# A change to a kernel

A Trainium2 kernel in raw Bass. Each change is traced through the code before it is run; then its result is given, and at the end why.

## The inputs

From the reference program:

~~~python
kernel_name = 'mk_flamingo_gated_d2_seqx_r8_798c54'
~~~

The reference program's inputs, by name, type and shape:

~~~text
x: float32 [4, 256, 256]
ctx_1024: float32 [4, 256, 128]
g_xattn: float32 [2]
g_ffn: float32 [2]
L0_xattn_in_proj_w: float32 [256, 128]
L0_xattn_conv_w: float32 [256, 1, 4]
L0_xattn_conv_b: float32 [256]
L0_xattn_x_proj_w: float32 [40, 256]
L0_xattn_dt_proj_w: float32 [256, 8]
L0_xattn_dt_proj_b: float32 [256]
L0_xattn_A_log: float32 [256, 16]
L0_xattn_D: float32 [256]
L0_ffn_gate_w: float32 [256, 768]
L0_ffn_up_w: float32 [256, 768]
L0_ffn_down_w: float32 [768, 256]
L0_ffn_gate_scale: float32 [768]
L0_ffn_up_scale: float32 [768]
L0_ffn_down_scale: float32 [256]
L1_xattn_Wq: float32 [256, 256]
L1_xattn_bq: float32 [256]
L1_xattn_Wk: float32 [128, 256]
L1_xattn_bk: float32 [256]
L1_xattn_Wv: float32 [128, 256]
L1_xattn_bv: float32 [256]
L1_xattn_Wkv_dca: float32 [128, 512]
L1_xattn_bkv_dca: float32 [512]
L1_xattn_qn_w: float32 [16]
L1_xattn_qn_b: float32 [16]
L1_xattn_kn_w: float32 [16]
L1_xattn_kn_b: float32 [16]
L1_xattn_kn_dca_w: float32 [16]
L1_xattn_kn_dca_b: float32 [16]
L1_xattn_Wo: float32 [256, 256]
L1_xattn_bo: float32 [256]
L1_ffn_gate_w: float32 [8, 256]
L1_ffn_router_bias: float32 [8]
L1_ffn_W1: float32 [8, 256, 176]
L1_ffn_W3: float32 [8, 256, 176]
L1_ffn_W2: float32 [8, 176, 256]
L1_ffn_sw1: float32 [352, 256]
L1_ffn_sw3: float32 [352, 256]
L1_ffn_sw2: float32 [256, 352]
~~~

## The kernel

This version passes the check below. Parts that the changes do not touch are left out, as marked.

~~~python
from contextlib import ExitStack
import concourse.bass as bass
from concourse import mybir
P = 128
ALU = mybir.AluOpType
ACT = mybir.ActivationFunctionType
F32 = mybir.dt.float32
F32R = mybir.dt.float32r
F8 = mybir.dt.float8e4
U32 = mybir.dt.uint32
AX_X = mybir.AxisListType.X
B, L, D, DC = 4, 256, 256, 128
T2 = L // P
K2 = D // P
NS, DTR, TAPS = 16, 8, 4
FF = 768
MF = FF // P
# ... lines 18 to 20 left out
E, INTER, SHARED = 8, 176, 352
HID = E * INTER + SHARED
MM = -(-HID // P)
MG = E * INTER // P
HP = H // 2
# ... lines 26 to 30 left out
R_DS, R_BQ, R_BO, R_QW, R_QB, R_RB, R_KW, R_KB, R_G, R_KM, R_TR = 0, 256, 512, 768, 784, 800, 808, 840, 872, 876, 884
R_N = R_TR + E * E
PER = dict(
# ... lines 34 to 39 left out
    gu=MF, g_tanh=MF, g_a=MF, h_ff=MF, down=1, dsc=1, x2=1,
# ... lines 41 to 43 left out
    bstat=4, bvar=1, brstd=1, bxh=2, bT_ps=1, bT=1, b_hi=1, b_lo=1, xc=1,
# ... lines 45 to 48 left out
def build(nc, x, ctxT, w_in, w_xp, w_dt, w_gu, w_dn, w_q, w_kv, w_kvd, w_o, w_gate, w13, w2, kvb, vecs, rows, gsel, cst, out):
    with ExitStack() as es:
# ... lines 51 to 69 left out
        wo = sb("wo", [P, K2, D])
        wgate = sb("wgate", [P, K2, E])
        w13_hi = sb("w13_hi", [P, MM, K2, 2, P], F32R)
        w13_lo = sb("w13_lo", [P, MM, K2, 2, P], F32R)
# ... lines 74 to 92 left out
        cv = sb("cv", [P, 2, L])
        u2 = sb("u2", [P, 2, L])
# ... lines 95 to 106 left out
        xa = sb("xa", [P, T2, D])
        ctxR = sb("ctxR", [DC, 3, P])
        xb = sb("xb", [P, T2, D])
        work = sb("work", [P, 10, L])
        xh = sb("xh", [P, T2, D])
# ... lines 112 to 125 left out
        kT = sb("kT", [P, HP, L], F32R)
        qT = sb("qT", [P, HP, L], F32R)
# ... lines 128 to 134 left out
        gT = sb("gT", [2 * E, L], F32R)
        xc = sb("xc", [P, T2, D])
        bw = sb("bw", [P, 5, L])
        bxh = bw[:, 0:2, :]
        rk = bw[:, 4, :].rearrange("p (a t f) -> p a t f", a=2, t=T2)
        bst = sb("bst", [P, T2, 6])
        bmv = sb("bmv", [P, T2, 2])
        bv = sb("bv", [P, T2])
        br = sb("br", [P, T2])
# ... lines 144 to 147 left out
        RAW = 4
# ... lines 149 to 151 left out
        sem = {name: es.enter_context(nc.semaphore(name)) for name in PER}
        once = {name: es.enter_context(nc.semaphore(name)) for name in ONCE}
        raw_in = [es.enter_context(nc.semaphore(f"raw_in{i}")) for i in range(RAW)]
# ... lines 155 to 158 left out
        def at(name, b, n):
# ... lines 160 to 166 stand in the diff
            eng.wait_ge(raw_in[i % RAW], 16 * (i // RAW + 1))
        cident = cv[:, 0, 0:P + BCR]
        EARLY = [(vec[:, :], vecs), (row[:, :], rows), (win[:, :], w_in), (wxp[:, :, :], w_xp), (cident, cst),
                 (du[:, 0, :], w_dt), (hb[0:2 * E].rearrange("p a b c -> p (a b c)")[:, 0:MG * P], gsel)]
        LATER = [(kv_bias[:, :, :], kvb), (wkv[:, :], w_kv), (wkvd[:, :], w_kvd), (wq[:, :, :], w_q),
                 (wgate[:, :, :], w_gate), (wo[:, :, :], w_o), (w2s[:, :, :], w2)]
# ... lines 173 to 176 left out
        def raw(i):
# ... lines 178 to 189 stand in the diff
            return [2, 4, 5], 6, [(bw[:, 0, :], bw[:, 1, :], bw[:, 2, :]), (work[:, 0, :], work[:, 1, :], work[:, 2, :])]
        def together(*parts):
            steps = [[next(p), i, p] for i, p in enumerate(parts)]
            while steps:
                step = min(steps, key=lambda s: s[:2])
                step[0] = next(step[2], None)
# ... lines 196 to 205 left out
        def _(sp):
            def load_ctx(b):
                sp.dma_start(ctx[:, :], ctxT[b]).then_inc(ctx_in, 16)
            def load_x(b):
                sp.dma_start(xin[:, :, :], x[b].rearrange("(t p) d -> p t d", p=P)).then_inc(x_in, 16)
            def load_ctxR(b):
                sp.dma_start(ctxR[:, 0, :], ctxT[b, :, 0:P]).then_inc(ctxR_in, 16)
                sp.dma_start(ctxR[:, 1, 0:MAIN - P], ctxT[b, :, P:MAIN]).then_inc(ctxR_in, 16)
                sp.dma_start(ctxR[:, 2, MAIN - P:P], ctxT[b, :, MAIN:L]).then_inc(ctxR_in, 16)
# ... lines 215 to 229 stand in the diff
                yield T["xproj"]
                if b + 1 < B:
                    sp.wait_ge(*at("xi", b, 1))
                    load_ctx(b + 1)
                yield T["y"]
                if b + 1 < B:
                    sp.wait_ge(*at("x1", b, 1))
                    load_x(b + 1)
            def keys(b):
                yield T["kT"]
                if b + 1 < B:
                    sp.wait_ge(*at("kv_ps", b, 1))
                    load_ctxR(b + 1)
            def attention(b):
                yield T["wo"]
            def mixture(b):
                yield T["out"]
                sp.wait_ge(*at("xo", b, 1))
                sp.dma_start(out[b].rearrange("(t p) d -> p t d", p=P), xo[:, :, :]).then_inc(stored, 16)
            load_ctx(0)
            for dst, src in EARLY:
                sp.dma_start(dst, src).then_inc(once["early"], 16)
            load_x(0)
            sp.wait_ge(once["zeros_set"], ZEROED)
            load_ctxR(0)
            schedule(mamba, keys, attention, mixture, weights)
            sp.wait_ge(stored, 16 * B)
        @block.gpsimd
        def _(g):
# ... lines 259 to 271 left out
                g.tensor_scalar(vsth[1][:, h, 2 * HD + 1:2 * HD + 2], vec[:, V_MM + 1:V_MM + 2], 1.0, 0.0, ALU.mult, ALU.add).then_inc(once["pool_step"], 1)
# ... lines 273 to 307 stand in the diff
        @block.scalar
        def _(a):
            a.wait_ge(once["early"], 16 * len(EARLY))
            al = vec[:, V_AL:V_AL + 2 * NS].rearrange("p (a n) -> p a n", a=2)
            a.activation(negA[:, :, :], al, ACT.Exp).then_inc(once["act_step"], 1)
            a.activation(tg[:, :], row[:, R_G:R_G + 4], ACT.Tanh).then_inc(once["act_step"], 1)
            a.activation(identR[:, :], cident[:, 0:P], ACT.Copy).then_inc(once["ident_r"], 1)
            a.activation(selBC, cident[0:2 * BCR, P:P + BCR], ACT.Copy).then_inc(once["ident_r"], 1)
            a.activation(gselR, hb[0:2 * E].rearrange("p a b c -> p (a b c)")[:, 0:MG * P].rearrange("p (m c) -> p m c", m=MG), ACT.Copy).then_inc(once["ident_r"], 1)
            a.activation(wdt_hi[64:XR], du[64:XR, 0, :], ACT.Copy).then_inc(once["wdt_part"], 1)
# ... lines 318 to 336 stand in the diff
                    a.activation(sp_x[:, e, :], ps[:, 1, e * L:e * L + L], ACT.Abs, bias=vec[:, V_DTB + e:V_DTB + e + 1]).then_inc(sem["sp_abs"], 1)
                a.wait_ge(*at("sp_abs", b, 2))
                a.activation(sp_x, sp_x, ACT.Exp, scale=-1.0).then_inc(sem["sp_t"], 1)
                a.wait_ge(*at("sp_t", b, 1))
# ... lines 341 to 347 stand in the diff
                    a.activation(cs[:, n % 2, :], ps[:, 0, L:2 * L], ACT.Copy).then_inc(sem["c_sb"], 1)
                    if n >= 2:
                        a.wait_ge(*at("h", b, n - 1))
# ... lines 351 to 382 stand in the diff
                            a.wait_ge(*at("pv", b, h - 3))
                        slot = work[:, 2 * (h % 4):2 * (h % 4) + 2, :].rearrange("p a b -> p (a b)")
                        a.activation(slot, ps[:, 4 + h % 2, :], ACT.Exp).then_inc(sem["prob"], 1)
                    if h >= 3 and h % 2:
                        j = (h - 3) // 2
                        a.wait_ge(*at("pv", b, 2 * j + 2))
# ... lines 389 to 395 stand in the diff
                yield T["bln"]
# ... lines 397 to 403 stand in the diff
                a.activation(bT[:, :, :], b3x, ACT.Copy).then_inc(sem["bT"], 1)
                a.activation(bhi[:, :, :], b3x, ACT.Copy).then_inc(sem["b_hi"], 1)
# ... lines 406 to 416 stand in the diff
                    a.activation(temps[m % len(temps)][0], ps[:, hidden_banks[m % len(hidden_banks)], 0:L], ACT.Tanh, scale=0.5).then_inc(sem["m_tanh"], 1)
            schedule(mamba, keys, attention, mixture, weights)
        @block.vector
        def _(v):
# ... lines 421 to 435 left out
            setup(v.tensor_scalar(halfgs[:, :], vec[:, V_GS:V_GS + MF], 0.5, None, ALU.mult))
            setup(v.tensor_tensor(gsu[:, :], halfgs[:, :], vec[:, V_US:V_US + MF], ALU.mult))
            setup(v.tensor_scalar(dsb, dsb, tg[:, 2:3], None, ALU.mult))
            setup(v.tensor_scalar(gbo, gbo, tg[:, 1:2], None, ALU.mult))
            setup(v.tensor_scalar(qwb, qwb, HD ** -0.5, None, ALU.mult))
# ... lines 441 to 449 stand in the diff
                    v.tensor_scalar(f8[:, 1, :], r, 240.0, 0.5, ALU.max, ALU.mult, saturate=False).then_inc(once["q_big"], 1)
                    v.tensor_scalar(f8[:, 2, :], r, -240.0, 0.5, ALU.min, ALU.mult, saturate=False).then_inc(once["q_big"], 1)
                    v.wait_ge(once["q_big"], 2 * i + 2)
                    v.wait_ge(once["q_clip"], i + 1)
                    v.scalar_tensor_tensor(qtmp, f8[:, 1, :], 2.0, f8[:, 0, :], ALU.mult, ALU.add).then_inc(once["q_sum"], 1)
                    v.wait_ge(once["q_sum"], i + 1)
                    dst = wgu[:, c].rearrange("p k w c -> p (k w c)") if kind == "gu" else wdn[:, 2 * c:2 * c + 2, :].rearrange("p a b -> p (a b)")
                    v.scalar_tensor_tensor(dst, f8[:, 2, :], 2.0, qtmp, ALU.mult, ALU.add).then_inc(once["q_out"], 1)
# ... lines 458 to 464 left out
                for i, w in enumerate(wide_w):
                    heads = w.shape[1]
# ... lines 467 to 473 left out
                    v.tensor_tensor(w, w, mean.rearrange("p (h a) -> p h a", a=1).to_broadcast([P, heads, HD]), ALU.subtract).then_inc(once["centred"], 1)
            def mamba(b):
# ... lines 476 to 480 left out
                for t in range(T2):
# ... lines 482 to 487 stand in the diff
                v.wait_ge(*at("xpad", b, 1))
                v.wait_ge(*at("conv_tanh", b, 0))
                for k in range(TAPS):
                    for e in range(2):
# ... lines 492 to 494 left out
                        if k == 0:
                            i = v.tensor_scalar(cv[:, e, :], xpad[:, e, 0:L], w, vec[:, V_CB + e:V_CB + e + 1], ALU.mult, ALU.add)
                        else:
                            i = v.scalar_tensor_tensor(cv[:, e, :], xpad[:, e, k:k + L], w, cv[:, e, :], ALU.mult, ALU.add)
                        i.then_inc(sem["conv" if k == TAPS - 1 else "conv_step"], 1)
# ... lines 500 to 520 stand in the diff
                v.wait_ge(*at("sp_step", b, 1))
                v.tensor_tensor(sp_q, sp_q, sp_x, ALU.mult).then_inc(sem["sp_step"], 1)
                v.wait_ge(*at("sp_step", b, 3))
# ... lines 524 to 529 stand in the diff
                v.wait_ge(*at("sp_step", b, 6))
# ... lines 531 to 533 left out
                v.scalar_tensor_tensor(du[:, :, :], dt_sb[:, :, :], 0.5, u2[:, :, :], ALU.mult, ALU.mult).then_inc(sem["du"], 1)
# ... lines 535 to 548 left out
                v.wait_ge(*at("y_red", b, NS))
                for e in range(2):
# ... lines 551 to 566 stand in the diff
                v.tensor_tensor(qk[:, :, :, :], qk[:, :, :, :], w, ALU.mult).then_inc(sem[last], 1)
                v.wait_ge(*at(last, b, 1))
# ... lines 569 to 575 stand in the diff
                    return kv_bias[:, i:i + n, :].rearrange("p t (h c) -> p t h c", h=H)
                def by_token(c0):
                    return row[:, c0:c0 + T2 * HD].rearrange("p (t a c) -> p t a c", t=T2, a=1).to_broadcast([P, T2, H, HD])
                v.tensor_tensor(qk[:, :, :, :], kv[:, :, :, 0:HD], bias(0, 2), ALU.add).then_inc(sem["kv"], 1)
                v.tensor_tensor(vsth[0][:, :, 0:HD], kv[:, 0, :, HD:], bias(2, 1)[:, 0], ALU.add).then_inc(sem["vst"], 1)
# ... lines 581 to 595 stand in the diff
                    v.bn_stats(part[:, t, :], src[:, t, :]).then_inc(sem[stat], 1)
                v.wait_ge(*at(stat, b, 4 * i + 2))
                for t in range(T2):
# ... lines 599 to 604 stand in the diff
            def attention(b):
                a_norm = ((lst, lmv, lv, lr), ("lstat", "lvar", "lrstd", "xh"))
                def by_head(i):
# ... lines 608 to 625 stand in the diff
                v.wait_ge(*at("dsc", b, 1))
                v.wait_ge(*at("xc", b, 0))
# ... lines 628 to 634 stand in the diff
                yield T["q"]
                v.wait_ge(*at("q_ps", b, 1))
# ... lines 637 to 649 stand in the diff
                    mh = mx[:, t, 4 * hg:4 * hg + 4, :].rearrange("p (a b) w -> p b a w", b=2)
# ... lines 651 to 656 left out
                v.tensor_copy(ms[:, :, :, :, 0], mx[:, :, :, :]).then_inc(sem["mstack"], 1)
# ... lines 658 to 664 stand in the diff
                        v.wait_ge(*at("ctok", b, j))
# ... lines 666 to 669 left out
                    v.wait_ge(*at("o_step", b, 2 * j + 2))
# ... lines 671 to 688 stand in the diff
                    k_ += 1
# ... lines 690 to 693 left out
                router(v.tensor_scalar(score, rt[:, 0], 0.5, 0.5, ALU.mult, ALU.add))
# ... lines 695 to 708 left out
                router(v.tensor_scalar(rs[:, :], rs[:, :], 1e-12, None, ALU.max))
                router(v.reciprocal(rs[:, :], rs[:, :]))
                router(v.tensor_tensor(rt[:, 5], rt[:, 4], rs[:, :].rearrange("p (t a) -> p t a", a=1).to_broadcast([P, T2, E]), ALU.mult))
                v.tensor_copy(gst[:, :, 0:E], rt[:, 5]).then_inc(sem["gates"], 1)
                v.wait_ge(*at("gates", b, 1))
# ... lines 714 to 720 stand in the diff
# ... lines 721 to 726 left out
                    if m < MG:
# ... lines 728 to 734 stand in the diff
                            v.wait_ge(*at("y2_part", b, m - 1))
                        v.tensor_tensor(hg, t2, ps[:, gate_bank, 0:L], ALU.mult).then_inc(sem["hg"], 1)
                    else:
# ... lines 738 to 744 stand in the diff
            schedule(mamba, keys, attention, mixture, weights)
        @block.tensor
        def _(pe):
            def transposes(src, dst, id_):
                for i in range(2):
                    for k in range(2):
                        last = pe.transpose(dst(i, k), src[:, i, k * P:k * P + P], id_)
                return last
            def mamba(b):
# ... lines 754 to 773 left out
                def spread(n):
# ... lines 775 to 777 left out
                    for w in range(2):
                        r = w * NS + n
# ... lines 780 to 793 stand in the diff
                        mm = pe.transpose(ps[:, 0, t * D + e * P:t * D + e * P + P], cv[:, e, t * P:t * P + P], ident)
                mm.then_inc(sem["yT"], 1)
            def stack_transposes(t, done):
                for j in range(HP):
                    src = st[:, t, 2 * j:2 * j + 2, :].rearrange("p h c -> p (h c)")
                    mm = pe.transpose(psR[:, 6 - 2 * t + j // 4, (j % 4) * P:(j % 4) * P + P], src, identR[:, :])
                mm.then_inc(sem[done], 1)
            def keys(b):
                yield T["kv"]
                pe.wait_ge(ctxR_in, b * 48 + 48)
                pe.wait_ge(*at("x3", b, 0))
# ... lines 805 to 810 left out
                pe.wait_ge(*at("kstack", b, 5))
# ... lines 812 to 815 left out
            def xh_transposes(b, i):
                pe.wait_ge(*at("xh", b, 2 * i + 2))
                for t in range(T2):
                    for k in range(K2):
                        mm = pe.transpose(b7x[:, k, t * P:t * P + P], xh[:, t, k * P:k * P + P], ident)
                mm.then_inc(sem["xT_ps"], 1)
            def attention(b):
# ... lines 823 to 829 stand in the diff
                        mm = pe.matmul(ps[:, 7, t * D:t * D + D], work[:, 4 + m, t * P:t * P + P], wdn[:, m, :],
                                       start=(m == 0 and t == 0), stop=(m == MF - 1), skip_group_check=True)
                    if m == MF - 1:
                        mm.then_inc(sem["down"], 1)
                if b == 0:
# ... lines 835 to 840 stand in the diff
# ... lines 841 to 845 left out
                    mm.then_inc(sem["gu"], 1)
                    if m >= 2:
                        down(m - 2)
# ... lines 849 to 857 stand in the diff
                        mm = pe.matmul(ps[:, 4, t * D:t * D + D], xT[:, k, t * P:t * P + P], wq[:, k, :], start=(k == 0), stop=(k == K2 - 1))
                mm.then_inc(sem["q_ps"], 1)
                yield T["qT"]
                pe.wait_ge(*at("q_hi2", b, 1))
                pe.wait_ge(*at("qstack", b, 4))
# ... lines 863 to 866 left out
                for i in range(8):
                    yield T["scores"] + DT["scores"] * i
                    t, hg = i // 4, i % 4
                    if i == 0:
                        pe.wait_ge(*at("qT", b, 2))
                    if i >= 2:
                        pe.wait_ge(*at("mx", b, 2 * (i - 1)))
                    for h in range(4):
                        hh = 4 * hg + h
# ... lines 876 to 882 stand in the diff
                for h in range(H + 3):
                    yield T["heads"] + DT["heads"] * h
                    if h == 0:
                        pe.wait_ge(*at("qT", b, 4))
# ... lines 887 to 908 left out
                yield T["wo"]
                pe.wait_ge(*at("ctok", b, HP))
                for t in range(T2):
# ... lines 912 to 917 stand in the diff
                        mm = pe.matmul(ps[:, 5, t * D:t * D + D], xT[:, k, t * P:t * P + P], wo[:, k, :], start=(k == 0), stop=(k == K2 - 1))
                mm.then_inc(sem["wo_ps"], 1)
            def mixture(b):
                yield T["bxT"]
                pe.wait_ge(*at("xo", b, 0))
                pe.wait_ge(*at("bxh", b, 2))
                for t in range(T2):
# ... lines 925 to 941 stand in the diff
                    pe.wait_ge(once["raw_lo"], MM)
                hidden_banks, gate_bank, temps = place(b)
                def second(m):
# ... lines 945 to 948 left out
                    mm.then_inc(sem["y2" if m == MM - 1 else "y2_part"], 1)
                for m in range(MM):
# ... lines 951 to 954 left out
                    for w in range(2):
                        o = ps[:, hidden_bank, w * L:w * L + L]
                        for k in range(K2):
                            pe.matmul(o, w13_hi[:, m, k, w, :], bhi[:, k, :], start=(k == 0), stop=False)
                            pe.matmul(o, w13_hi[:, m, k, w, :], blo[:, k, :], start=False, stop=False)
                            mm = pe.matmul(o, w13_lo[:, m, k, w, :], bhi[:, k, :], start=False, stop=(k == K2 - 1))
                    mm.then_inc(sem["h13"], 1)
# ... lines 962 to 968 stand in the diff
                            pe.wait_ge(*at("hg", b, m))
                        pe.matmul(ps[:, gate_bank, 0:L], gselR[:, m, :], gT[:, :], start=True, stop=True).then_inc(sem["gate"], 1)
                yield T["out"]
                second(MM - 2)
                second(MM - 1)
# ... lines 974 to 979 left out
def kernel(**inputs):
# ... lines 981 to 995 left out
    gu = np.stack([by_k(f["gate_w"]), by_k(f["up_w"])], 2)
    gu = gu.reshape(P, K2, 2, MF, P).transpose(0, 3, 1, 2, 4).reshape(P, MF, 512)
# ... lines 998 to 1001 left out
    w13 = np.stack([by_k(w1), by_k(w3)], 2).reshape(P, K2, 2, MM, P).transpose(0, 3, 1, 2, 4).reshape(P, MM, 512)
    def heads(k, v):
# ... lines 1004 to 1063 left out
~~~

## The check

Each version is built for the chip and then run in the instruction-level simulator with its race detector on. The run must end, and the outputs must be finite and agree with the reference within bounds. A version can fail by a data race, a semaphore race, a deadlock, NaN or inf, wrong values, a read of memory that it has not written, or a refusal by the build. The simulator fills memory that was never written with NaN and refuses most reads of bytes that still belong to an earlier tile.

## Change 1, to the kernel above

~~~diff
--- before.py
+++ after.py
@@ -160,7 +160,7 @@
             return sem[name], b * PER[name] + n + 1
         def bank(i, w=512, n=1):
             return ps[:, i:i + n, :].rearrange("p a b -> p (a b)")[:, 0:w]
-        chunks = [("gu", m) for m in range(MF)] + [("dn", c) for c in range(3)] + [("w13", m) for m in range(MM)]
+        chunks = [("w13", m) for m in range(MM)] + [("gu", m) for m in range(MF)] + [("dn", c) for c in range(3)]
         block = es.enter_context(nc.Block())
         QUANT = MF + 3
         def chunk_in(eng, i):
@@ -178,12 +178,14 @@
             return work[:, 2 * (i % RAW):2 * (i % RAW) + 2, :].rearrange("p a b -> p (a b)")
         def bankR(i, w, n):
             return psR[:, i:i + n, :].rearrange("p a b -> p (a b)")[:, 0:w]
-        T = dict(ln0=0, xT0=3, ffn=5, down=16, x2=18, q=21, qT=34, scores=36, m=47, heads=50, wo=76,
-                 kv=81, kstack=93, kT=95,
-                 bln=0.5, bxT=5, router=7, moe=20, out=97, quant=1, raw=26)
-        T.update({"in": 1, "xproj": 9, "dt": 12, "scan": 22, "y": 97})
-        DT = dict(ffn=1.8, scores=1.2, heads=1.3, moe=5.2, gate=2.6, scan=4.6, quant=2.2, raw=1.8)
-        EARLIER = 2.3
+        T = dict(ln0=0, xT0=3, ffn=5.5, down=17, x2=19, xT1=23, q=26, q2=34, qT=37.5, scores=40.5, m=54, heads=57.5, wo=83, x3=86,
+                 kv=87, k2=97, kT=101.5,
+                 bln=0.8, bxT=4, router=7, gT=10.5, moe=13, out=99,
+                 conv=3, u=7.5, xproj=9, dt=12, softplus=14, scan=22, y=101,
+                 quant=24, raw=1)
+        T["in"] = 1
+        DT = dict(ffn=1.8, scores=1.5, heads=1.35, moe=6, scan=4.8, quant=5, raw=1.5)
+        AFTER = 1
         def place(b):
             if b < B - 1:
                 return [2], 2, [(bw[:, 0, :], bw[:, 1, :], bw[:, 2, :])]
@@ -215,15 +217,15 @@
             def weights():
                 yield T["in"] - 1
                 for i, (kind, c) in enumerate(chunks):
-                    if i == QUANT + 2:
+                    if i == MM + 1:
                         for dst, src in LATER:
                             sp.dma_start(dst, src).then_inc(once["later"], 16)
                     if RAW <= i:
-                        if i - RAW < QUANT:
-                            sp.wait_ge(once["q_clip"], i - RAW + 1)
-                            sp.wait_ge(once["q_big"], 2 * (i - RAW + 1))
+                        if i - RAW < MM:
+                            sp.wait_ge(once["raw_lo"], i - RAW + 1)
                         else:
-                            sp.wait_ge(once["raw_lo"], i - RAW - QUANT + 1)
+                            sp.wait_ge(once["q_clip"], i - RAW - MM + 1)
+                            sp.wait_ge(once["q_big"], 2 * (i - RAW - MM + 1))
                     src = w_gu[:, c] if kind == "gu" else w_dn[:, 512 * c:512 * c + 512] if kind == "dn" else w13[:, c]
                     sp.dma_start(raw(i), src).then_inc(raw_in[i % RAW], 16)
             def mamba(b):
@@ -273,35 +275,34 @@
             def weights():
                 for m in range(MM):
                     yield T["raw"] + DT["raw"] * m
-                    i = QUANT + m
                     g.wait_ge(once["raw_hi"], m + 1)
-                    g.tensor_tensor(w13_lo[:, m].rearrange("p k w c -> p (k w c)"), raw(i),
+                    g.tensor_tensor(w13_lo[:, m].rearrange("p k w c -> p (k w c)"), raw(m),
                                     w13_hi[:, m].rearrange("p k w c -> p (k w c)").bitcast(F32), ALU.subtract).then_inc(once["raw_lo"], 1)
             def mamba(b):
-                yield T["in"]
+                yield T["conv"]
                 g.wait_ge(*at("zvar", b, 1))
                 g.tensor_tensor(zr[:, :], zv[:, :], mhalf[:, 0:T2], ALU.pow).then_inc(sem["zrstd"], 1)
                 for n in range(NS):
-                    yield T["scan"] + DT["scan"] * n
+                    yield T["scan"] + DT["scan"] * n + AFTER
                     g.wait_ge(*at("h", b, n + 1))
                     g.wait_ge(*at("c_sb", b, n + 1))
                     hn = hb[:, n % 3]
                     cb = cs[:, n % 2, :].rearrange("p (a l) -> p a l", a=1).to_broadcast([P, 2, L])
                     g.tensor_tensor(hn, hn, cb, ALU.mult).then_inc(sem["p"], 1)
             def keys(b):
-                yield T["kv"]
+                yield T["k2"] - 5.5
                 g.wait_ge(*at("kvar", b, 1))
                 g.tensor_tensor(hs[:, 3, :], hs[:, 2, :], mhalf[:, :], ALU.pow).then_inc(sem["krstd"], 1)
             def attention(b):
                 for i, key in enumerate(("ln0", "x2")):
-                    yield T[key]
+                    yield T[key] + AFTER
                     g.wait_ge(*at("lvar", b, i + 1))
                     g.tensor_tensor(lr[:, :], lv[:, :], mhalf[:, 0:T2], ALU.pow).then_inc(sem["lrstd"], 1)
-                yield T["q"]
+                yield T["q2"] - 5.5
                 g.wait_ge(*at("qvar", b, 1))
                 g.tensor_tensor(hs[:, 3, :], hs[:, 2, :], mhalf[:, :], ALU.pow).then_inc(sem["qrstd"], 1)
             def mixture(b):
-                yield T["bln"]
+                yield T["bln"] + AFTER
                 g.wait_ge(*at("bvar", b, 1))
                 g.tensor_tensor(br[:, :], bv[:, :], mhalf[:, 0:T2], ALU.pow).then_inc(sem["brstd"], 1)
             schedule(mamba, keys, attention, mixture, weights)
@@ -318,19 +319,19 @@
             def weights():
                 for m in range(MM):
                     yield T["raw"] + DT["raw"] * m
-                    chunk_in(a, QUANT + m)
-                    a.activation(w13_hi[:, m].rearrange("p k w c -> p (k w c)"), raw(QUANT + m), ACT.Copy).then_inc(once["raw_hi"], 1)
+                    chunk_in(a, m)
+                    a.activation(w13_hi[:, m].rearrange("p k w c -> p (k w c)"), raw(m), ACT.Copy).then_inc(once["raw_hi"], 1)
             def mamba(b):
-                yield T["in"]
+                yield T["u"] - AFTER
+                a.wait_ge(*at("conv", b, 2))
+                a.activation(u2[:, :, :], cv[:, :, :], ACT.Tanh, scale=0.5).then_inc(sem["conv_tanh"], 1)
                 a.wait_ge(*at("zhat", b, 2))
                 a.wait_ge(*at("y_red", b, 0))
                 a.activation(zt[:, :, :], zh[:, :, :], ACT.Tanh, scale=0.5).then_inc(sem["ztanh"], 1)
-                a.wait_ge(*at("conv", b, 2))
-                a.activation(u2[:, :, :], cv[:, :, :], ACT.Tanh, scale=0.5).then_inc(sem["conv_tanh"], 1)
-                yield T["xproj"]
+                yield T["xproj"] + AFTER
                 a.wait_ge(*at("xdbl", b, 1))
                 a.activation(stack[0:XR, :], ps[0:XR, 0, 0:L], ACT.Copy, scale=0.5).then_inc(sem["bc_hi"], 1)
-                yield T["dt"]
+                yield T["dt"] + AFTER
                 a.wait_ge(*at("dt_pre", b, 1))
                 a.wait_ge(*at("y_red", b, 0))
                 for e in range(2):
@@ -341,7 +342,7 @@
                 a.activation(sp_l, sp_x, ACT.Ln, bias=1.0).then_inc(sem["sp_ln"], 1)
                 a.wait_ge(*at("dt", b, 1))
                 for n in range(NS):
-                    yield T["scan"] + DT["scan"] * n
+                    yield T["scan"] + DT["scan"] * n - AFTER
                     a.wait_ge(*at("bc", b, n + 1))
                     if n >= 2:
                         a.wait_ge(*at("p", b, n - 1))
@@ -351,32 +352,32 @@
                     for e in range(2):
                         a.activation(dA[:, n % 2, e, 1:L], dt_sb[:, e, 1:L], ACT.Exp, scale=negA[:, e, n:n + 1]).then_inc(sem["dA"], 1)
             def keys(b):
-                yield T["kT"]
+                yield T["kT"] + AFTER
                 for t in range(T2):
                     a.wait_ge(*at("kT_ps", b, t + 1))
                     a.activation(kT[:, :, t * P:t * P + P], bankR(6 - 2 * t, 1024, 2).rearrange("p (j c) -> p j c", j=HP), ACT.Copy).then_inc(sem["kT"], 1)
             def attention(b):
-                yield T["xT0"]
+                yield T["xT0"] + AFTER
                 a.wait_ge(*at("xT_ps", b, 1))
                 a.activation(xhi[:, :, :], b7x, ACT.Copy).then_inc(sem["x_hi"], 1)
                 for m in range(MF):
-                    yield T["ffn"] + DT["ffn"] * m
+                    yield T["ffn"] + DT["ffn"] * m + AFTER
                     a.wait_ge(*at("gu", b, m + 1))
                     if m >= 2:
                         a.wait_ge(*at("g_a", b, m - 1))
                     a.activation(work[:, m % 2, :], ps[:, 4 + m % 3, 0:L], ACT.Tanh, scale=halfgs[:, m:m + 1]).then_inc(sem["g_tanh"], 1)
-                yield T["x2"]
+                yield T["xT1"] + AFTER / 2
                 a.wait_ge(*at("xT_ps", b, 2))
                 a.activation(xT[:, :, :], b7x, ACT.Copy).then_inc(sem["xT"], 1)
                 for r in range(2):
-                    yield T["m"] if r else T["qT"]
+                    yield (T["m"] if r else T["qT"]) + AFTER
                     for t in range(T2):
                         a.wait_ge(*at("qT_ps", b, 2 * r + t + 1))
                         if r:
                             a.wait_ge(*at("s_ps", b, 8))
                         a.activation(qT[:, :, t * P:t * P + P], bankR(6 - 2 * t, 1024, 2).rearrange("p (j c) -> p j c", j=HP), ACT.Copy).then_inc(sem["qT"], 1)
                 for h in range(H + 2):
-                    yield T["heads"] + DT["heads"] * h
+                    yield T["heads"] + DT["heads"] * h + AFTER / 2
                     if h < H:
                         a.wait_ge(*at("st_ps", b, h + 1))
                         if h >= 4:
@@ -389,7 +390,7 @@
                         if j >= 2:
                             a.wait_ge(*at("oT_ps", b, j - 1))
                         a.activation(work[:, 8 + j % 2, :], ps[:, 6 + j % 2, 0:L], ACT.Copy).then_inc(sem["o_sb"], 1)
-                yield T["wo"]
+                yield T["wo"] + AFTER
                 a.wait_ge(*at("cT_ps", b, 1))
                 a.activation(xT[:, :, :], ps[:, 4, :].rearrange("p (k c) -> p k c", k=K2), ACT.Copy).then_inc(sem["cT"], 1)
             def mixture(b):
@@ -397,7 +398,7 @@
                 a.wait_ge(*at("x3", b, 1))
                 a.wait_ge(*at("xo", b, 0))
                 a.activation(xc[:, :, :], xb[:, :, :], ACT.Copy).then_inc(sem["xc"], 1)
-                yield T["bxT"]
+                yield T["bxT"] + AFTER
                 if b:
                     a.wait_ge(stored, b * 16)
                 a.wait_ge(*at("bT_ps", b, 1))
@@ -406,11 +407,12 @@
                 yield T["router"]
                 a.wait_ge(*at("lg", b, 1))
                 a.activation(rt[:, 0], ps[:, 2, 0:T2 * E].rearrange("p (t e) -> p t e", t=T2), ACT.Tanh, scale=0.5).then_inc(sem["lg_tanh"], 1)
+                yield T["gT"] + AFTER
                 a.wait_ge(*at("gT_ps", b, 1))
                 a.activation(gT[:, :], psR[0:2 * E, 2, 0:L], ACT.Copy).then_inc(sem["gT"], 1)
                 hidden_banks, gate_bank, temps = place(b)
                 for m in range(MM):
-                    yield T["moe"] + DT["moe"] * m
+                    yield T["moe"] + DT["moe"] * m + AFTER
                     a.wait_ge(*at("h13", b, m + 1))
                     if m >= len(temps):
                         a.wait_ge(*at("m_a", b, m - len(temps) + 1))
@@ -441,9 +443,9 @@
             def weights():
                 for i in range(QUANT):
                     yield T["quant"] + DT["quant"] * i
-                    kind, c = chunks[i]
-                    chunk_in(v, i)
-                    r = raw(i)
+                    kind, c = chunks[MM + i]
+                    chunk_in(v, MM + i)
+                    r = raw(MM + i)
                     if i:
                         v.wait_ge(once["q_out"], i)
                     v.tensor_scalar(f8[:, 0, :], r, 240.0, -240.0, ALU.min, ALU.max, saturate=False).then_inc(once["q_clip"], 1)
@@ -482,6 +484,7 @@
                     v.bn_aggr(zmv[:, t, :], zst[:, t, :]).then_inc(sem["zstat"], 1)
                 v.wait_ge(*at("zstat", b, 4))
                 v.tensor_scalar(zv[:, :], zmv[:, :, 1], LN_EPS, None, ALU.add).then_inc(sem["zvar"], 1)
+                yield T["conv"]
                 v.wait_ge(*at("xi", b, 1))
                 v.wait_ge(*at("p", b, 0))
                 v.tensor_copy(xpad[:, :, TAPS - 1:], ps[:, 0, :].rearrange("p (e l) -> p e l", e=2)).then_inc(sem["xpad"], 1)
@@ -500,21 +503,23 @@
                 v.wait_ge(*at("zrstd", b, 1))
                 for t in range(T2):
                     v.tensor_scalar(zh[:, t, :], xin[:, t, :], zmv[:, t, 0:1], zr[:, t:t + 1], ALU.subtract, ALU.mult).then_inc(sem["zhat"], 1)
+                yield T["u"]
                 v.wait_ge(*at("conv_tanh", b, 1))
                 v.scalar_tensor_tensor(u2[:, :, :], u2[:, :, :], 1.0, cv[:, :, :], ALU.add, ALU.mult).then_inc(sem["u"], 1)
                 v.wait_ge(*at("ztanh", b, 1))
                 v.scalar_tensor_tensor(zg[:, :, :], zt[:, :, :], 1.0, zh[:, :, :], ALU.add, ALU.mult).then_inc(sem["zg"], 1)
-                yield T["xproj"]
+                yield T["xproj"] + 2 * AFTER
                 v.wait_ge(*at("bc_hi", b, 1))
                 for r in (BCR, 3 * BCR):
                     hi = stack[r:min(r + BCR, XR), :]
                     v.scalar_tensor_tensor(hi, ps[r:min(r + BCR, XR), 0, 0:L], 0.5, hi.bitcast(F32), ALU.mult, ALU.subtract).then_inc(sem["bc_lo"], 1)
-                yield T["dt"]
+                yield T["softplus"]
                 v.wait_ge(*at("dt_pre", b, 1))
                 v.wait_ge(*at("zg", b, 1))
                 v.wait_ge(*at("sp_abs", b, 2))
                 for e in range(2):
                     v.tensor_scalar(sp_r[:, e, :], ps[:, 1, e * L:e * L + L], vec[:, V_DTB + e:V_DTB + e + 1], 0.0, ALU.add, ALU.max).then_inc(sem["sp_relu"], 1)
+                yield T["softplus"] + AFTER
                 v.wait_ge(*at("sp_t", b, 1))
                 v.tensor_scalar(sp_q, sp_x, -0.25, 1.0 / 3.0, ALU.mult, ALU.add).then_inc(sem["sp_step"], 1)
                 v.tensor_scalar(sp_m, sp_x, 1.0 / 32.0, None, ALU.is_lt).then_inc(sem["sp_step"], 1)
@@ -524,6 +529,7 @@
                 v.scalar_tensor_tensor(sp_q, sp_q, -0.5, sp_x, ALU.add, ALU.mult).then_inc(sem["sp_step"], 1)
                 v.wait_ge(*at("sp_step", b, 4))
                 v.scalar_tensor_tensor(sp_q, sp_q, 1.0, sp_x, ALU.add, ALU.mult).then_inc(sem["sp_step"], 1)
+                yield T["softplus"] + 3 * AFTER
                 v.wait_ge(*at("sp_step", b, 5))
                 v.wait_ge(*at("sp_ln", b, 1))
                 v.copy_predicated(sp_l, sp_m, sp_q).then_inc(sem["sp_step"], 1)
@@ -551,16 +557,18 @@
                     v.scalar_tensor_tensor(cv[:, e, :], u2[:, e, :], halfD[:, e:e + 1], ps[:, 1, e * L:e * L + L], ALU.mult, ALU.add).then_inc(sem["ys"], 1)
                 v.wait_ge(*at("ys", b, 2))
                 v.tensor_tensor(cv[:, :, :], cv[:, :, :], zg[:, :, :], ALU.mult).then_inc(sem["yz"], 1)
+                yield T["y"] + 2 * AFTER
                 v.wait_ge(*at("yT", b, 1))
                 v.wait_ge(*at("x2", b, 0))
                 v.scalar_tensor_tensor(xa[:, :, :], ps[:, 0, :].rearrange("p (t d) -> p t d", t=T2), tgh[:, :], xin[:, :, :], ALU.mult, ALU.add).then_inc(sem["x1"], 1)
-            def head_norm(b, w, bias, step, var, rstd, last):
+            def head_norm(b, key, w, bias, step, var, rstd, last):
                 ssq, ve, rs_ = hs[:, 1, :], hs[:, 2, :], hs[:, 3, :]
                 v.tensor_tensor(sq, qk[:, :, :, :], qk[:, :, :, :], ALU.mult).then_inc(sem[step], 1)
                 v.wait_ge(*at(step, b, 1))
                 v.tensor_reduce(ssq, sq, AX_X, ALU.add).then_inc(sem[step], 1)
                 v.wait_ge(*at(step, b, 2))
                 v.tensor_scalar(ve, ssq, 1.0 / HD, QK_EPS, ALU.mult, ALU.add).then_inc(sem[var], 1)
+                yield key
                 v.wait_ge(*at(rstd, b, 1))
                 v.tensor_tensor(qk[:, :, :, :], qk[:, :, :, :], rs_.rearrange("p (t h a) -> p t h a", t=T2, a=1).to_broadcast([P, T2, H, HD]), ALU.mult).then_inc(sem[step], 1)
                 v.wait_ge(*at(step, b, 3))
@@ -569,7 +577,7 @@
                 v.tensor_tensor(qk[:, :, :, :], qk[:, :, :, :], bias, ALU.add).then_inc(sem[last], 1)
                 v.wait_ge(*at(last, b, 2))
             def keys(b):
-                yield T["kv"]
+                yield T["kv"] + AFTER
                 v.wait_ge(*at("kv_ps", b, 1))
                 kv = ps[:, 4:6, :].rearrange("p t (h c) -> p t h c", h=H)
                 def bias(i, n):
@@ -581,15 +589,14 @@
                 for i, c in ((0, 0), (1, HD + 1)):
                     v.scalar_tensor_tensor(vsth[1][:, :, c:c + HD], kv[:, 1, :, HD:], vec[:, V_MM + i:V_MM + i + 1], bias(3 + i, 1)[:, 0], ALU.mult, ALU.add).then_inc(sem["vst"], 1)
                 v.wait_ge(*at("kv", b, 1))
-                head_norm(b, by_token(R_KW), by_token(R_KB), "kstep", "kvar", "krstd", "kstack")
-                yield T["kstack"]
+                yield from head_norm(b, T["k2"], by_token(R_KW), by_token(R_KB), "kstep", "kvar", "krstd", "kstack")
                 v.tensor_copy(st[:, :, :, 0:HD], qk[:, :, :, :]).then_inc(sem["kstack"], 1)
                 v.tensor_copy(st[:, :, :, 2 * HD:3 * HD], qk[:, :, :, :]).then_inc(sem["kstack"], 1)
                 km = row[:, R_KM:R_KM + T2 * 4].rearrange("p (t a c) -> p t a c", t=T2, a=1).to_broadcast([P, T2, H, 4])
                 v.tensor_copy(st[:, :, :, 3 * HD:3 * HD + 4], km).then_inc(sem["k_m"], 1)
                 v.wait_ge(*at("kstack", b, 3))
                 v.tensor_tensor(st[:, :, :, HD:2 * HD], qk[:, :, :, :], st[:, :, :, 0:HD].bitcast(F32), ALU.subtract).then_inc(sem["kstack"], 1)
-            def layer_norm(b, i, src, dst, stats, names):
+            def layer_norm(b, i, key, src, dst, stats, names):
                 stat, var, rstd, done = names
                 part, mv, ve, rs_ = stats
                 for t in range(T2):
@@ -599,6 +606,7 @@
                     v.bn_aggr(mv[:, t, :], part[:, t, :]).then_inc(sem[stat], 1)
                 v.wait_ge(*at(stat, b, 4 * i + 4))
                 v.tensor_scalar(ve[:, :], mv[:, :, 1], LN_EPS, None, ALU.add).then_inc(sem[var], 1)
+                yield key
                 v.wait_ge(*at(rstd, b, i + 1))
                 for t in range(T2):
                     v.tensor_scalar(dst[:, t, :], src[:, t, :], mv[:, t, 0:1], rs_[:, t:t + 1], ALU.subtract, ALU.mult).then_inc(sem[done], 1)
@@ -608,18 +616,18 @@
                     return qwb[:, i, :].rearrange("p (t a c) -> p t a c", t=1, a=1).to_broadcast([P, T2, H, HD])
                 yield T["ln0"]
                 v.wait_ge(*at("x1", b, 1))
-                layer_norm(b, 0, xa, xh, *a_norm)
-                yield T["xT0"]
+                yield from layer_norm(b, 0, T["xT0"] - AFTER, xa, xh, *a_norm)
+                yield T["xT0"] + 2 * AFTER
                 v.wait_ge(*at("x_hi", b, 1))
                 v.tensor_tensor(xlo[:, :, :], b7x, xhi[:, :, :].bitcast(F32), ALU.subtract).then_inc(sem["x_lo"], 1)
                 for m in range(MF):
-                    yield T["ffn"] + DT["ffn"] * m
+                    yield T["ffn"] + DT["ffn"] * m + 2 * AFTER
                     v.wait_ge(*at("g_tanh", b, m + 1))
                     g, u = ps[:, 4 + m % 3, 0:L], ps[:, 4 + m % 3, L:2 * L]
                     v.scalar_tensor_tensor(work[:, 2 + m % 2, :], work[:, m % 2, :], 1.0, g, ALU.add, ALU.mult).then_inc(sem["g_a"], 1)
                     v.wait_ge(*at("g_a", b, m + 1))
                     v.scalar_tensor_tensor(work[:, 4 + m, :], work[:, 2 + m % 2, :], gsu[:, m:m + 1], u, ALU.mult, ALU.mult).then_inc(sem["h_ff"], 1)
-                yield T["down"]
+                yield T["down"] + AFTER
                 v.wait_ge(*at("down", b, 1))
                 ds2 = dsb.rearrange("p (a d) -> p a d", a=1).to_broadcast([P, T2, D])
                 v.tensor_tensor(xh[:, :, :], b7x, ds2, ALU.mult).then_inc(sem["dsc"], 1)
@@ -628,7 +636,7 @@
                 v.tensor_tensor(xb[:, :, :], xh[:, :, :], xa[:, :, :], ALU.add).then_inc(sem["x2"], 1)
                 yield T["x2"]
                 v.wait_ge(*at("x2", b, 1))
-                layer_norm(b, 1, xb, xh, *a_norm)
+                yield from layer_norm(b, 1, T["xT1"] - AFTER, xb, xh, *a_norm)
                 bo2 = gbo.rearrange("p (a d) -> p a d", a=1).to_broadcast([P, T2, D])
                 v.wait_ge(*at("xh", b, 4))
                 v.tensor_tensor(xb[:, :, :], xb[:, :, :], bo2, ALU.add).then_inc(sem["xbo"], 1)
@@ -637,13 +645,13 @@
                 bq2 = row[:, R_BQ:R_BQ + D].rearrange("p (a d) -> p a d", a=1).to_broadcast([P, T2, D])
                 v.tensor_tensor(qk[:, :, :, :].rearrange("p t h c -> p t (h c)"), ps[:, 4, :].rearrange("p (t d) -> p t d", t=T2), bq2, ALU.add).then_inc(sem["q"], 1)
                 v.wait_ge(*at("q", b, 1))
-                head_norm(b, by_head(0), by_head(1), "qstep", "qvar", "qrstd", "qstack")
+                yield from head_norm(b, T["q2"], by_head(0), by_head(1), "qstep", "qvar", "qrstd", "qstack")
                 v.tensor_copy(st[:, :, :, 0:HD], qk[:, :, :, :]).then_inc(sem["qstack"], 1)
                 v.wait_ge(*at("qstack", b, 3))
                 v.tensor_tensor(st[:, :, :, 2 * HD:3 * HD], qk[:, :, :, :], st[:, :, :, 0:HD].bitcast(F32), ALU.subtract).then_inc(sem["qstack"], 1)
                 v.tensor_copy(st[:, :, :, HD:2 * HD], qk[:, :, :, :]).then_inc(sem["q_hi2"], 1)
                 for i in range(8):
-                    yield T["scores"] + DT["scores"] * i
+                    yield T["scores"] + DT["scores"] * i + AFTER
                     t, hg = i // 4, i % 4
                     v.wait_ge(*at("s_ps", b, i + 1))
                     sc = bank(4 + 2 * (i % 2), 1024, 2).rearrange("p (b a c) -> p b a c", b=2, a=2)
@@ -658,7 +666,7 @@
                 v.wait_ge(*at("mstack", b, 1))
                 v.tensor_tensor(ms[:, :, :, :, 1], mx[:, :, :, :], ms[:, :, :, :, 0].bitcast(F32), ALU.subtract).then_inc(sem["mstack"], 1)
                 for j in range(HP):
-                    yield T["heads"] + DT["heads"] * (2 * j + 4)
+                    yield T["heads"] + DT["heads"] * (2 * j + 5)
                     v.wait_ge(*at("oT_ps", b, j + 1))
                     o = ps[:, 6 + j % 2, L:2 * L].rearrange("p (a c) -> p a c", a=4)
                     if j:
@@ -671,18 +679,18 @@
                     dst = ctok[:, :, 2 * j:2 * j + 2, :]
                     src = opr[:, :, :, :].rearrange("p (t h) w c -> p t h w c", t=T2)
                     v.tensor_tensor(dst, src[:, :, :, 0], src[:, :, :, 1], ALU.add).then_inc(sem["ctok"], 1)
-                yield T["wo"]
+                yield T["x3"]
                 v.wait_ge(*at("wo_ps", b, 1))
                 v.wait_ge(*at("xbo", b, 1))
                 v.scalar_tensor_tensor(xb[:, :, :], ps[:, 5, :].rearrange("p (t d) -> p t d", t=T2), tg[:, 1:2], xb[:, :, :], ALU.mult, ALU.add).then_inc(sem["x3"], 1)
             def mixture(b):
                 yield T["bln"]
                 v.wait_ge(*at("x3", b, 1))
-                layer_norm(b, 0, xb, bxh, (bst, bmv, bv, br), ("bstat", "bvar", "brstd", "bxh"))
-                yield T["bxT"]
+                yield from layer_norm(b, 0, T["bxT"] - AFTER, xb, bxh, (bst, bmv, bv, br), ("bstat", "bvar", "brstd", "bxh"))
+                yield T["bxT"] + 2 * AFTER
                 v.wait_ge(*at("b_hi", b, 1))
                 v.tensor_tensor(blo[:, :, :], b3x, bhi[:, :, :].bitcast(F32), ALU.subtract).then_inc(sem["b_lo"], 1)
-                yield T["router"]
+                yield T["router"] + AFTER
                 k_ = 0
                 def router(i):
                     nonlocal k_
@@ -714,7 +722,7 @@
                 v.tensor_tensor(gst[:, :, E:2 * E], rt[:, 5], gst[:, :, 0:E].bitcast(F32), ALU.subtract).then_inc(sem["gates"], 1)
                 hidden_banks, gate_bank, temps = place(b)
                 for m in range(MM):
-                    yield T["moe"] + DT["moe"] * m
+                    yield T["moe"] + DT["moe"] * m + 2 * AFTER
                     v.wait_ge(*at("m_tanh", b, m + 1))
                     hidden_bank = hidden_banks[m % len(hidden_banks)]
                     h1, h3 = ps[:, hidden_bank, 0:L], ps[:, hidden_bank, L:2 * L]
@@ -728,7 +736,7 @@
                         if m >= len(temps):
                             v.wait_ge(*at("hg", b, m - len(temps) + 1))
                         v.scalar_tensor_tensor(t2, t1, 0.5, h3, ALU.mult, ALU.mult).then_inc(sem["m_b"], 1)
-                        yield T["moe"] + DT["moe"] * m + DT["gate"]
+                        yield T["moe"] + DT["moe"] * m + 4 * AFTER
                         v.wait_ge(*at("gate", b, m + 1))
                         v.wait_ge(*at("m_b", b, m + 1))
                         if m >= 2:
@@ -738,7 +746,7 @@
                         if m >= 2:
                             v.wait_ge(*at("y2_part", b, m - 1))
                         v.scalar_tensor_tensor(hg, t1, 0.5, h3, ALU.mult, ALU.mult).then_inc(sem["hg"], 1)
-                yield T["out"]
+                yield T["out"] + 2 * AFTER
                 v.wait_ge(*at("y2", b, 1))
                 v.wait_ge(*at("xc", b, 1))
                 v.scalar_tensor_tensor(xo[:, :, :], b3x, tg[:, 3:4], xc[:, :, :], ALU.mult, ALU.add).then_inc(sem["xo"], 1)
@@ -780,14 +788,14 @@
                         mm = pe.matmul(ps[:, 0, w * L:w * L + L], selBC[:, r:r + 1].to_broadcast([2 * BCR, P]), stack[0:2 * BCR, :], start=True, stop=True)
                     mm.then_inc(sem["bc"], 1)
                 for n in range(NS + 3):
-                    yield T["scan"] + DT["scan"] * n - EARLIER
+                    yield T["scan"] + DT["scan"] * n - 2 * AFTER
                     if n < NS:
                         spread(n)
                     if n >= 3:
                         k = n - 3
                         pe.wait_ge(*at("p", b, k + 1))
                         pe.matmul(ps[:, 1, :], ident, hb[:, k % 3].rearrange("p e l -> p (e l)"), start=(k == 0), stop=(k == NS - 1)).then_inc(sem["y_red"], 1)
-                yield T["y"]
+                yield T["y"] + AFTER
                 pe.wait_ge(*at("yz", b, 1))
                 for e in range(2):
                     for t in range(T2):
@@ -823,7 +831,6 @@
                 yield T["xT0"]
                 pe.wait_ge(*at("kT", b, 2))
                 xh_transposes(b, 0)
-                pe.wait_ge(*at("x_lo", b, 1))
                 def down(m):
                     pe.wait_ge(*at("h_ff", b, m + 1))
                     for t in range(T2):
@@ -835,6 +842,8 @@
                     pe.wait_ge(once["q_out"], QUANT)
                 for m in range(MF):
                     yield T["ffn"] + DT["ffn"] * m
+                    if m == 0:
+                        pe.wait_ge(*at("x_lo", b, 1))
                     if m >= 3:
                         pe.wait_ge(*at("h_ff", b, m - 2))
                     for w in range(2):
@@ -849,9 +858,10 @@
                 yield T["down"]
                 down(MF - 2)
                 down(MF - 1)
-                yield T["x2"]
+                yield T["xT1"]
                 pe.wait_ge(*at("dsc", b, 1))
                 xh_transposes(b, 1)
+                yield T["xT1"] + AFTER
                 pe.wait_ge(*at("xT", b, 1))
                 for t in range(T2):
                     for k in range(K2):
@@ -876,7 +886,7 @@
                         mm = pe.matmul(ps[:, 4 + 2 * (i % 2) + h % 2, (h // 2) * L:(h // 2) * L + L],
                                        rows_of(qT, hh, 3 * HD)[:, t * P:t * P + P], rows_of(kT, hh, 3 * HD), start=True, stop=True)
                     mm.then_inc(sem["s_ps"], 1)
-                yield T["m"]
+                yield T["m"] + AFTER / 2
                 pe.wait_ge(*at("mstack", b, 2))
                 for t in range(T2):
                     stack_transposes(t, "qT_ps")
@@ -912,6 +922,7 @@
                     for k in range(K2):
                         mm = pe.transpose(ps[:, 4, k * L + t * P:k * L + t * P + P], ctok[:, t, 8 * k:8 * k + 8, :].rearrange("p h c -> p (h c)"), ident)
                 mm.then_inc(sem["cT_ps"], 1)
+                yield T["wo"] + 1.5 * AFTER
                 pe.wait_ge(*at("cT", b, 1))
                 for t in range(T2):
                     for k in range(K2):
@@ -925,17 +936,19 @@
                     for k in range(K2):
                         mm = pe.transpose(b3x[:, k, t * P:t * P + P], bxh[:, t, k * P:k * P + P], ident)
                 mm.then_inc(sem["bT_ps"], 1)
+                yield T["bxT"] + 1.5 * AFTER
                 pe.wait_ge(*at("bT", b, 1))
                 for t in range(T2):
                     for k in range(K2):
                         mm = pe.matmul(ps[:, 2, t * E:t * E + E], bT[:, k, t * P:t * P + P], wgate[:, k, :], start=(k == 0), stop=(k == K2 - 1))
                 mm.then_inc(sem["lg"], 1)
-                yield T["router"]
+                yield T["gT"]
                 pe.wait_ge(*at("lg_tanh", b, 1))
                 pe.wait_ge(*at("gates", b, 2))
                 for t in range(T2):
                     mm = pe.transpose(psR[0:2 * E, 2, t * P:t * P + P], gst[:, t, :], identR[:, :])
                 mm.then_inc(sem["gT_ps"], 1)
+                yield T["moe"] - AFTER / 4
                 pe.wait_ge(*at("gT", b, 1))
                 pe.wait_ge(*at("b_lo", b, 1))
                 if b == 0:
@@ -962,7 +975,7 @@
                     if m >= 2:
                         second(m - 2)
                     if m < MG:
-                        yield T["moe"] + DT["moe"] * m + DT["gate"]
+                        yield T["moe"] + DT["moe"] * m + 3 * AFTER
                         if gate_bank == hidden_bank:
                             pe.wait_ge(*at("m_b", b, m + 1))
                         elif m:
~~~

### Trace

1. The diff, hunk by hunk.
- `chunks`: w13 goes first (MM = 14), then 6 gu and 3 dn; 23 chunks pass through the four `raw` slots in `work[:, 0:8]`.
- `T`/`DT`: new keys; `kstack`, `DT["gate"]` and `EARLIER` go, `AFTER = 1` comes.
- SP `weights`: the LATER trigger moves to i == 15; slot reuse waits on `raw_lo` and then on `q_clip`/`q_big`.
- Pool: `raw(m)` replaces `raw(QUANT + m)`; new keys.
- ACT: `chunk_in(a, m)`; `conv_tanh` moves before `ztanh`; keys get `+ AFTER`; a `gT` yield is added.
- DVE: `chunks[MM + i]`; new yields at conv, u, softplus (three) and y; `head_norm` and `layer_norm` become generators.
- PE: the `x_lo` wait moves into m == 0; new yields at xT1, wo, bxT, gT and moe.

2. Does the chunk order still protect the slots? Chunk i = 4 waits `raw_lo` >= 1. Pool increments that after reading `raw(0)`, and Pool itself waited on `raw_hi`, which ACT increments after its own read. Middle: i = 14 waits `raw_lo` >= 11, covering chunk 10, the last user of slot 2. i = 17 waits for 14. i = 18 waits `q_clip` >= 1 and `q_big` >= 2, covering chunk 14 in slot 2. Last: i = 22 waits `q_clip` >= 5 and `q_big` >= 10, covering chunk 18. Every reader of the slot is covered.

3. Are the arrival counts unambiguous? `chunk_in` waits on `raw_in[i % RAW]` for `16 * (i // RAW + 1)`. Slot 2 gets chunks 2, 6, 10, 14, 18 and 22, and each load is issued only after the preceding one was consumed. The Trainium skill warns that two DMAs in flight on one semaphore can fill each other's count; here only one is ever in flight per semaphore. This closes on the SP waits.

4. Does FFN of batch 0 overwrite raw data in `work`? PE waits `once["q_out"], QUANT` before its first gu matmul, and ACT's write to `work[:, m % 2, :]` waits `gu`. `q_out` 9 follows all nine quantisations, whose loads follow all 14 `raw_lo`. Closed. The homes of `f8` and `qtmp` are in lines left out, so their overlap with the scan at the new quant times cannot be checked.

5. Are the generators called properly? All five printed calls use `yield from`, with the key as third argument of `layer_norm` and second of `head_norm`. Python binds them correctly. No printed line still names a removed key.

6. The body of `schedule` is left out, but `together` is printed: it repeatedly takes the part with the smallest key, ties going to the lower index. A block between two yields is emitted whole. The order on each engine is therefore the order of these keys. Attention's `ln0` key is 0 and it waits `x1` of its own b, made by mamba at `T["y"] + 2 * AFTER` = 103. So attention(b) belongs to the round after mamba(b), and runs merged with mamba(b+1). The question for each wait is whether its producer can sit behind a blocked instruction.

7. Early mamba. DVE at 1 makes `zvar`; Pool at 3 makes `zrstd`; DVE at 3 consumes it after the conv. ACT at 6.5 does `conv_tanh` and then `ztanh`, both fed by DVE at 3. DVE at 7.5 uses both. No inversion.

8. xproj and softplus on ACT. The block after `yield T["dt"] + AFTER` has key 13. It contains both Abs activations, Exp, Ln, and then, with no yield between, `a.wait_ge(*at("dt", b, 1))`. Only after that wait comes `for n in range(NS):` with its first yield at 21. So ACT's key-13 block does not end until `dt` is incremented.

9. When can DVE increment `dt`? DVE's softplus is now three blocks, at 14, 15 and 17. The last holds `v.copy_predicated(sp_l, sp_m, sp_q)` and the wait `at("sp_step", b, 6)`. The line raising `dt` falls in lines left out, but `dt_sb` needs `sp_l` after the predicated copy, and `du` reads `dt_sb` just after, so it lies in the key-17 block. ACT at 13 therefore waits for DVE at 17.

10. What stands on DVE between 14 and 17? The attention FFN has DVE keys 5.5 + 1.8m + 2: 7.5, 9.3, 11.1, 12.9, 14.7, 16.5. For m = 4 the key is 14.7, after mamba's 14 and before its 15. That block starts with `v.wait_ge(*at("g_tanh", b, m + 1))`, five tanh results of that batch.

11. Where is the fifth tanh on ACT? ACT's FFN keys are 5.5 + 1.8m + 1: 6.5, 8.3, 10.1, 11.9, 13.7, 15.5. m = 4 has 13.7, behind mamba's key 13. So ACT sits at the `dt` wait of mamba(b+1) with tanh m = 4 queued behind it; DVE sits at `g_tanh` with `dt` queued behind it. The Trainium skill states that the ScalarE and VectorE queues are strict FIFO, so neither engine can pass its blocked instruction. This is a cycle.

12. Does some other producer break it? Of the printed lines only that ACT line increments `g_tanh`, and `sem["g_tanh"]` is cumulative over batches, so surplus counts are unlikely. Was the older order free of it? There ACT's and DVE's softplus were both single blocks at 12, and DVE's FFN m = 4 had key 12.2, after the block that makes `dt`. The three-way split, with the wait left in ACT's key-13 block, creates the inversion.

13. Round 0 has no attention; its ACT weight blocks up to 20.5 may follow 13, and DVE needs none of them before 17, quant starting at 24. The cycle first appears when mamba(1) meets attention(0).

14. A second instance: mixture on DVE at 13 + 2 = 15 ties with softplus + 1, still before 17. It waits `m_tanh` 1 from ACT at key 14, also behind 13. The same blockage would recur there in a later round.

15. Weighing: slot reuse, arrival counts and generator calls close. The ACT `dt` wait against DVE's `g_tanh` wait is fixed by program order, so no timing avoids it. The remaining doubt is the hidden merge in `schedule`, though the `ln0`/`y` keys fit only overlapped rounds. The forecast is a deadlock in the first round where attention and mamba overlap.

Verdict before the run: it deadlocks (chance of passing: 8 in 100).

### Result

The version deadlocked.

~~~text
DeadlockException: Deadlock detected!
simulate(): machine quiescent with 35 timeline(s) still parked — deadlock:
  core 0 I-130: parked on SemWait { wait: SyncWait { sync_type: semaphore, id: 133, ant_name: Some("x1"), wait_mode: sem_ge_imm, wait_value: Some(3), wait_reg: None }, receive_overhead_ns: 0 }
  core 0 I-2052: parked on SemWait { wait: SyncWait { sync_type: semaphore, id: 153, ant_name: Some("g_tanh"), wait_mode: sem_ge_imm, wait_value: Some(6), wait_reg: None }, receive_overhead_ns: 7 }
  core 0 I-387: parked on SemWait { wait: SyncWait { sync_type: semaphore, id: 145, ant_name: Some("lvar"), wait_mode: sem_ge_imm, wait_value: Some(3), wait_reg: None }, receive_overhead_ns: 35 }
[cut]
~~~

## Trying a fix

Steps 8 to 11 found it: in `at`, `g_tanh` 6 is batch 0, m = 4, whose tanh sits behind ACT's `dt` wait of mamba(1). `x1` 3 (batch 1) and `lvar` 3 (batch 0, second norm) lie downstream; the list is cut. The `dt` wait needs its own later key.

~~~diff
--- before.py
+++ after.py
@@ -341,4 +341,5 @@
                 a.wait_ge(*at("sp_t", b, 1))
                 a.activation(sp_l, sp_x, ACT.Ln, bias=1.0).then_inc(sem["sp_ln"], 1)
+                yield T["scan"] - AFTER
                 a.wait_ge(*at("dt", b, 1))
                 for n in range(NS):
~~~

ACT's `dt` wait moves to key 21, after DVE's 17, so the tanh blocks at 13.7, 14 and 15.5 go first. The wait still precedes every read of `dt_sb`, and no count changes. The other printed waits have producers that can be reached; `ctok` at 83.15 against PE's 83 closes no cycle. Left-out yields in the scan and in PE's mamba, or a race further on, remain the risk. Chance of passing: 82 in 100.

The patched version passed the check.

The run confirms that the cycle is gone: the patched version passes, though it was not run on a chip. The patch cures the fault and gives up no part of the change. The forecast's "every read of `dt_sb`" is too wide: DVE reads it for `du` at key 17, and of the printed reads only ACT's in the scan loop come after the moved wait. The batches given for `x1` and `lvar` rest on left-out `PER` entries.

## Why change 1 failed

The rule that decides comes from the code and the Trainium skill: the keys fix each engine's order, and ScalarE and VectorE queues are strict FIFO, so a wait holds up all that is queued behind it. A chip would hang too; not run.

The trace in hindsight. Steps 8 to 11 decided the verdict, and they hold. One clause of step 4 is too strong: by step 2's counts the loads of chunks 14 to 16 wait for `raw_lo` 11 to 13, and only chunk 17 waits for 14, which is still enough for `q_out` 9 to follow all 14. Step 10's five results become the printed 6 through the 1 that `at` adds, an offset the trace never mentions. Step 9 places `dt` by inference, since its line is left out. Steps 6 and 13 inferred the overlap from keys because the body of `schedule` is left out. The printed part of the message shows no wait on `dt`; the stop at `g_tanh` 6, together with the pass once that one wait was moved, bears out both the overlap and step 9. Step 14's second cycle was not reached, and the patched version lacks it, since the `dt` wait is at 21. Step 4's doubt over `f8` and `qtmp` was harmless here: the patched version passed with the new quant keys in place.

To carry over. When a block in a key-ordered merge of in-order engine streams is split or moved, compare every wait's key with its producer's key on the other engine, including waits left at the tail of a block, before the next yield. A wait keyed before its producer deadlocks only where something ahead of the producer waits, directly or through other engines, for work queued behind that wait.
